# A change to a kernel

A Trainium2 kernel in raw Bass. Each change is traced through the code before it is run; then its result is given, and at the end why.

## The inputs

The reference program's inputs, by name, type and shape:

~~~text
x: float32 [32, 64, 128]
ctx_1024: float32 [32, 64, 128]
mask_SxS2_ik0: int32 [64, 64]
mask_Bx1x1xS2_if1: int32 [32, 1, 1, 64]
L0_xattn_sa_wq: float32 [128, 128]
L0_xattn_sa_bq: float32 [128]
L0_xattn_sa_wk: float32 [128, 128]
L0_xattn_sa_bk: float32 [128]
L0_xattn_sa_wv: float32 [128, 128]
L0_xattn_sa_bv: float32 [128]
L0_xattn_sa_wo: float32 [128, 128]
L0_xattn_sa_bo: float32 [128]
L0_xattn_ca_wq: float32 [128, 128]
L0_xattn_ca_bq: float32 [128]
L0_xattn_ca_wk: float32 [128, 128]
L0_xattn_ca_bk: float32 [128]
L0_xattn_ca_wv: float32 [128, 128]
L0_xattn_ca_bv: float32 [128]
L0_xattn_ca_wo: float32 [128, 128]
L0_xattn_ca_bo: float32 [128]
L0_xattn_ff_w1: float32 [128, 512]
L0_xattn_ff_b1: float32 [512]
L0_xattn_ff_w2: float32 [512, 128]
L0_xattn_ff_b2: float32 [128]
L0_xattn_g1: float32 [128]
L0_xattn_b1: float32 [128]
L0_xattn_g2: float32 [128]
L0_xattn_b2: float32 [128]
L0_xattn_g3: float32 [128]
L0_xattn_b3: float32 [128]
L0_ffn_Wr: float32 [128, 8]
L0_ffn_router_bias: float32 [8]
L0_ffn_Wg: float32 [4, 128, 64]
L0_ffn_Wu: float32 [4, 128, 64]
L0_ffn_Wd: float32 [4, 64, 128]
L0_ffn_conv_w: float32 [4, 1, 128]
L0_ffn_conv_b: float32 [128]
~~~

## The kernel

This version passes the check below. Parts that the changes do not touch are left out, as marked.

~~~python
from contextlib import ExitStack
import concourse.bass as bass
from concourse import mybir
F32 = mybir.dt.float32
BF16 = mybir.dt.bfloat16
I32 = mybir.dt.int32
U32 = mybir.dt.uint32
ALU = mybir.AluOpType
ACT = mybir.ActivationFunctionType
AX_X = mybir.AxisListType.X
P = 128
SEQ = 64
HEADS, DK = 16, 8
PAIRS = 2
TOK = PAIRS * P
BATCH = TOK // SEQ
ROWS = 4
HR = HEADS // ROWS
FF = 4
EXP, INNER = 4, 64
NE = 8
TAPS = 4
VW = DK + 1
NEG = -float(2 ** 100)
EPS = 1e-5
COLS = ["sa_bq", "sa_bk", "sa_bv", "ca_bq", "ca_bk", "ca_bv", "g1", "b1", "g2", "b2",
        "ff0", "ff1", "ff2", "ff3", "tap0", "tap1", "tap2", "tap3"]
ROWV = ["sa_bo", "g1", "b1", "ca_bo", "g2", "b2", "ff_b2", "g3", "b3", "conv_b"]
C_ID, C_HEAD, C_IOTA, C_PAIR, C_POW = 0, P, P + HR, P + HR + NE, P + HR + NE + P
C_END = C_POW + 2 * PAIRS
def program(nc, x, ctx, mask_self, mask_cross, wq_s, wk_s, wv_s, wo_s, wq_c, wk_c, wv_c, wo_c,
            w1, w2, wr, wg, wu, wd, cols_d, rows_d, rb_d, const_d, out):
    GROUPS = x.shape[0] * SEQ // TOK
    SCALE = float(DK) ** -0.5
    def by_group(a):
        return a.rearrange("b s d -> (b s) d").rearrange("(g p t) d -> g t p d", p=PAIRS, t=P)
    x_g, ctx_g, out_g = by_group(x), by_group(ctx), by_group(out)
    with ExitStack() as stack:
        def sb(name, shape, dt=F32):
            return stack.enter_context(nc.sbuf_tensor(name, shape, dt))
        def sem(name):
            return stack.enter_context(nc.semaphore(name))
        bank = [stack.enter_context(nc.psum_tensor(f"bank{i}", [P, 512], F32)) for i in range(8)]
        S_BANK, PT_BANK = bank[0:2], bank[2:4]
        O_BANK, PROJ, POST, FFB = bank[4:8]
        w = {"S": {}, "C": {}}
        for ph in "SC":
            for n in ("q", "k", "v", "o"):
                w[ph][n] = sb(f"w{n}_{ph}", [P, P])
        w1_sb = sb("w1_sb", [P, FF * P])
        w2_sb = sb("w2_sb", [P, FF, P])
        wr_sb = sb("wr_sb", [P, NE])
        wgu_sb = sb("wgu_sb", [P, 2, EXP, INNER])
        wd_sb = sb("wd_sb", [P, 2, P])
        cols = sb("cols", [P, len(COLS)])
        rows = sb("rows", [P, len(ROWV), P])
        rb = sb("rb", [P, NE])
        const = sb("const", [P, C_END])
        msk_s = sb("msk_s", [SEQ, SEQ], I32)
        msk_c = sb("msk_c", [2, GROUPS * PAIRS, SEQ], I32)
        neg_s = sb("neg_s", [SEQ, SEQ], BF16)
        neg_c = sb("neg_c", [2, GROUPS * PAIRS, SEQ], BF16)
        pick_s = sb("pick_s", [SEQ, P], BF16)
        pick_c = sb("pick_c", [2, P], BF16)
        bqs = sb("bqs", [P, 2])
        bkh = {ph: sb(f"bkh_{ph}", [P, HR]) for ph in "SC"}
        diag = sb("diag", [P, TAPS, P])
        res1_b = sb("res1_b", [P, P])
        res2_b = sb("res2_b", [P, P])
        ident = const[:, C_ID:C_ID + P]
        headmask = const[:, C_HEAD:C_HEAD + HR]
        iota8 = const[:, C_IOTA:C_IOTA + NE]
        def col(name):
            return cols[:, COLS.index(name):COLS.index(name) + 1]
        def row(name):
            return rows[:, ROWV.index(name), :]
# ... lines 77 to 81 left out
        xn = sb("xn", [P, PAIRS, P])
        src_fm = {"S": sb("xnT", [P, TOK]), "C": sb("x1T", [P, TOK])}
# ... lines 84 to 86 left out
        qz = {ph: sb(f"qz_{ph}", [P, ROWS, TOK]) for ph in "SC"}
        kbd = {ph: sb(f"kbd_{ph}", [P, HR, TOK]) for ph in "SC"}
        vbd = {ph: sb(f"vbd_{ph}", [P, BATCH, HEADS // 2, 2, VW]) for ph in "SC"}
# ... lines 90 to 92 left out
        rsum = {ph: sb(f"rsum_{ph}", [P, 2 * HEADS]) for ph in "SC"}
        o_tm = {ph: sb(f"o_tm_{ph}", [P, PAIRS, P]) for ph in "SC"}
        oT = {ph: sb(f"oT_{ph}", [P, TOK]) for ph in "SC"}
        LN = ("pre", "S", "C", "3", "4")
        y = {n: sb(f"y_{n}", [P, PAIRS, P]) for n in ("S", "C", "3")}
        z = {n: sb(f"z_{n}", [P, PAIRS, P]) for n in ("S", "C", "3", "4")}
        res = {n: sb(f"res_{n}", [P, PAIRS, P]) for n in ("S", "C", "3")}
# ... lines 100 to 108 left out
        z4T = sb("z4T", [P, BATCH, TAPS - 1 + SEQ])
# ... lines 110 to 122 left out
        th = sb("th", [P, PAIRS, EXP * INNER])
        sig = sb("sig", [P, PAIRS, EXP * INNER])
        hid = sb("hid", [P, PAIRS, EXP * INNER])
# ... lines 126 to 128 left out
        pass_r = sb("pass_r", [P, PAIRS, P])
        rest = sb("rest", [P, PAIRS, P])
        y_out = sb("y_out", [P, PAIRS, P])
        small_loaded = sem("small_loaded")
        proj_loaded, ffn_loaded, mix_loaded = sem("proj_loaded"), sem("ffn_loaded"), sem("mix_loaded")
        x_loaded, ctx_loaded, xres_loaded, stored = (sem(n) for n in
                                                     ("x_loaded", "ctx_loaded", "xres_loaded", "stored"))
        dve_setup, pool_setup, setup_step = sem("dve_setup"), sem("pool_setup"), sem("setup_step")
        def both(name):
            return {ph: sem(f"{name}_{ph}") for ph in "SC"}
        scores_done, max_done, shift_done, exp_done = (both(n) for n in ("scores", "max", "shift", "exp"))
        probT_done, probT_copied, pv_done = (both(n) for n in ("probT", "probTc", "pv"))
        qk_done, v_done, kbd_ready, vbd_ready = (both(n) for n in ("qk", "v", "kbd", "vbd"))
        osum_step, o_ready, oT_done, oT_ready = (both(n) for n in ("osum", "o", "oTps", "oT"))
        y_done = {n: sem(f"yps_{n}") for n in ("S", "C", "3")}
        y_ready = {n: sem(f"y_{n}r") for n in ("S", "C", "3")}
        res_step = {n: sem(f"res_step_{n}") for n in ("S", "C", "3")}
        res_ready = {n: sem(f"res_{n}r") for n in ("S", "C", "3")}
# ... lines 147 to 153 left out
        zT_ready = {n: sem(f"zT_{n}r") for n in LN}
        encT_done, encT_ready = sem("encTps"), sem("encT_ready")
# ... lines 156 to 161 left out
        th_ready = [sem("th0"), sem("th1")]
        gate_step = [sem("gate_step0"), sem("gate_step1")]
        hid_ready = [sem("hid0"), sem("hid1")]
        hidc_ready = [sem("hidc0"), sem("hidc1")]
        hidT_done, hidT_ready, acc_done = sem("hidTps"), sem("hidT_ready"), sem("acc")
        pass_ready, rest_ready, out_ready = sem("pass_r_sem"), sem("rest_sem"), sem("out_sem")
        def live(g):
            return not isinstance(g, int) or 0 <= g < GROUPS
        def follows(g):
            return not isinstance(g, int) or g >= 1
        def slot(t, c):
            if c < 0:
                t, c = t - 1, c + 2 * ROWS
            return ("S", t, c) if c < ROWS else ("C", t - 1, c - ROWS)
# ... lines 176 to 181 left out
            return (other, ROWS * og + r + 3) if live(og) else None
        def parity(r):
            return r % 2
        PROJ_USES = [(kbd_ready["C"], -1), (vbd_ready["C"], -1), (hid_ready[1], -3), (kbd_ready["S"], 1),
                     (vbd_ready["S"], 1), (hidT_ready, -3)]
        POST_USES = [(encT_ready, -1), (zT_ready["S"], -1), (oT_ready["C"], -2), (y_ready["C"], -2),
                     (zT_ready["pre"], 1), (zT_ready["C"], -2), (oT_ready["S"], 0), (y_ready["S"], 0)]
        FFB_USES = [(y_ready["3"], -3), (out_ready, -4), (zT_ready["4"], -3), (er_ready, -3),
                    (hid_ready[0], -3), (h_ready[0], -2), (h_ready[1], -2)]
        def last_read(uses, n, t):
            for back in range(1, len(uses) + 1):
                m = n - back
                s, off = uses[m % len(uses)]
                g = t + off - (1 if m < 0 else 0)
                if live(g):
                    return s, g + 1
            return None
        def settle(eng):
            eng.wait_ge(small_loaded, 96)
        block = stack.enter_context(nc.Block())
        def run(eng, iteration):
            first, last = 4, GROUPS - 2
            for t in range(-1, first):
                iteration(t)
            with eng.Fori(first, last) as t:
                iteration(t)
            for t in range(last, GROUPS + 4):
                iteration(t)
        @block.sync
        def _(sp):
            def load_x(g):
                if follows(g):
                    sp.wait_ge(z_ready["pre"], g)
                sp.dma_start(x_tm[:], x_g[g]).then_inc(x_loaded, 16)
            def load_ctx(g):
                if follows(g):
                    sp.wait_ge(encT_done, g)
                sp.dma_start(ctx_tm[:], ctx_g[g]).then_inc(ctx_loaded, 16)
            def load_xres(g):
                if follows(g):
                    sp.wait_ge(xb3_ready, g)
                sp.dma_start(xres[:], x_g[g]).then_inc(xres_loaded, 16)
            load_x(0)
            sp.dma_start(const[:], const_d).then_inc(small_loaded, 16)
            sp.dma_start(cols[:], cols_d).then_inc(small_loaded, 16)
            for n, a in (("q", wq_s), ("k", wk_s), ("v", wv_s), ("o", wo_s)):
                sp.dma_start(w["S"][n][:], a).then_inc(proj_loaded, 16)
            sp.dma_start(msk_s[:], mask_self).then_inc(small_loaded, 16)
            sp.dma_start(msk_c[:], mask_cross.rearrange("(t b) i j k -> b t (i j k)", b=2)).then_inc(small_loaded, 16)
            sp.dma_start(rows[:].rearrange("p a m -> p (a m)"),
                         rows_d.broadcast_to([P, len(ROWV) * P])).then_inc(small_loaded, 16)
            sp.dma_start(rb[:], rb_d.broadcast_to([P, NE])).then_inc(small_loaded, 16)
            for n, a in (("q", wq_c), ("k", wk_c), ("v", wv_c), ("o", wo_c)):
                sp.dma_start(w["C"][n][:], a).then_inc(proj_loaded, 16)
            sp.dma_start(w1_sb[:], w1).then_inc(ffn_loaded, 16)
            sp.dma_start(w2_sb[:], w2.rearrange("(c p) n -> p c n", p=P)).then_inc(ffn_loaded, 16)
            sp.dma_start(wr_sb[:], wr).then_inc(mix_loaded, 16)
            sp.dma_start(wgu_sb[:, 0], wg.rearrange("e h i -> h e i")).then_inc(mix_loaded, 16)
            sp.dma_start(wgu_sb[:, 1], wu.rearrange("e h i -> h e i")).then_inc(mix_loaded, 16)
            sp.dma_start(wd_sb[:], wd.rearrange("(c e) i h -> (e i) c h", c=2)).then_inc(mix_loaded, 16)
            def iteration(t):
                if live(t - 4):
                    sp.wait_ge(out_ready, t - 3)
                    sp.dma_start(out_g[t - 4], y_out[:]).then_inc(stored, 16)
                if live(t - 3):
                    load_xres(t - 3)
                if live(t + 2):
                    load_x(t + 2)
                if live(t):
                    load_ctx(t)
            run(sp, iteration)
            sp.wait_ge(stored, 16 * GROUPS)
        @block.gpsimd
        def _(pool):
            for ph in "SC":
                nc.gpsimd.memset(qz[ph][:], 0.0)
                nc.gpsimd.memset(vbd[ph][:], 0.0)
            nc.gpsimd.memset(z4T[:], 0.0).then_inc(setup_step, 1)
            pool.wait_ge(setup_step, 1)
            for ph in "SC":
                nc.gpsimd.memset(vbd[ph][0:SEQ, :, :, 0, DK:VW], 1.0)
                nc.gpsimd.memset(vbd[ph][SEQ:P, :, :, 1, DK:VW], 1.0).then_inc(pool_setup, 1)
            pool.wait_ge(pool_setup, 2)
            pool.wait_ge(small_loaded, 96)
            nc.gpsimd.tensor_tensor(res1_b[:], row("b1"), row("ca_bo"), ALU.add)
            nc.gpsimd.tensor_tensor(res2_b[:], row("b2"), row("ff_b2"), ALU.add).then_inc(setup_step, 1)
            pool.wait_ge(setup_step, 2)
            def residual_self(g):
                pool.wait_ge(z_ready["pre"], g + 1)
                if follows(g):
                    pool.wait_ge(y_ready["S"], g)
                nc.gpsimd.tensor_tensor(res["S"][:], xn[:], pairs(row("sa_bo")), ALU.add).then_inc(res_ready["S"], 1)
            def residual(n, frm, gain, bias, g):
                pool.wait_ge(z_ready[frm], g + 1)
                if follows(g):
                    pool.wait_ge(y_ready[n], g)
                nc.gpsimd.tensor_tensor(res[n][:], z[frm][:], pairs(gain), ALU.mult).then_inc(res_step[n], 1)
                pool.wait_ge(res_step[n], g + 1)
                nc.gpsimd.tensor_tensor(res[n][:], res[n][:], pairs(bias), ALU.add).then_inc(res_ready[n], 1)
            def roots(n, g):
                if n in ("pre", "4"):
# ... lines 283 to 317 left out
            def add_passes(g):
                pool.wait_ge(pass_ready, g + 1)
                if follows(g):
                    pool.wait_ge(out_ready, g)
                nc.gpsimd.tensor_tensor(rest[:], pass_x[:], pass_r[:], ALU.add).then_inc(rest_ready, 1)
# ... lines 323 to 343 left out
                    weigh_hidden(t - 3)
                if live(t - 3):
                    add_passes(t - 3)
            run(pool, iteration)
        @block.vector
        def _(dve):
            def chain(s, g, n):
# ... lines 351 to 354 left out
                    ins.then_inc(s, 1)
                    dve.wait_ge(s, g * n + at[0])
                return link
            dve.wait_ge(small_loaded, 96)
            nc.vector.tensor_scalar(bqs[:, 0:1], col("sa_bq"), SCALE, None, ALU.mult)
            nc.vector.tensor_scalar(bqs[:, 1:2], col("ca_bq"), SCALE, None, ALU.mult)
            nc.vector.tensor_scalar(bkh["S"][:], headmask, col("sa_bk"), None, ALU.mult)
            nc.vector.tensor_scalar(bkh["C"][:], headmask, col("ca_bk"), None, ALU.mult)
            nc.vector.tensor_scalar(neg_s[:], msk_s[:], 0.0, NEG, ALU.is_equal, ALU.mult)
            nc.vector.tensor_scalar(neg_c[:], msk_c[:], 0.0, NEG, ALU.is_equal, ALU.mult)
            for b in range(2):
                nc.vector.tensor_copy(pick_s[:, b * SEQ:(b + 1) * SEQ], const[0:SEQ, 0:SEQ])
            nc.vector.tensor_copy(pick_c[:], const[0:2, C_PAIR:C_PAIR + P])
            for k in range(TAPS):
                last = nc.vector.tensor_scalar(diag[:, k, :], ident, col(f"tap{k}"), None, ALU.mult)
            last.then_inc(dve_setup, 1)
            def soften(t, c):
                ph, g, r = slot(t, c)
                if not live(g):
# ... lines 374 to 420 left out
            def heads_out(ph, g):
                o = O_BANK[:, 0:2 * HEADS * VW].rearrange("p (h c) -> p h c", c=VW)
                dve.wait_ge(pv_done[ph], ROWS * (g + 1))
                nc.vector.reciprocal(rsum[ph][:], o[:, :, DK]).then_inc(osum_step[ph], 1)
                dve.wait_ge(osum_step[ph], g + 1)
                if follows(g):
                    dve.wait_ge(oT_done[ph], g)
                nc.vector.tensor_tensor(
                    o_tm[ph][:].rearrange("p a (h d) -> p (a h) d", d=DK), o[:, :, 0:DK],
                    rsum[ph][:].rearrange("p (h d) -> p h d", d=1).broadcast_to([P, 2 * HEADS, DK]),
                    ALU.mult).then_inc(o_ready[ph], 1)
            def route(g):
# ... lines 433 to 460 left out
                if follows(g):
                    dve.wait_ge(hidc_ready[PAIRS - 1], g)
                link(nc.vector.tensor_tensor(
                    cw[:], chosen[:], wsum[:].rearrange("p (a m) -> p a m", m=1).broadcast_to([P, PAIRS, NE]), ALU.mult))
                nc.vector.tensor_scalar(cwh[:], cw[:, :, 0:EXP], 0.5, None, ALU.mult)
                nc.vector.tensor_tensor(c46[:], cw[:, :, EXP], cw[:, :, EXP + 2], ALU.add).then_inc(cw_ready, 1)
            def gate(g, p, psum):
                dve.wait_ge(th_ready[p], g + 1)
                nc.vector.scalar_tensor_tensor(out=sig[:, p], in0=th[:, p], scalar=1.0, in1=psum[:, 0:TOK],
                                               op0=ALU.add, op1=ALU.mult).then_inc(gate_step[p], 1)
                dve.wait_ge(gate_step[p], g + 1)
                if follows(g):
                    dve.wait_ge(hidc_ready[p], g)
                nc.vector.tensor_tensor(hid[:, p], psum[:, TOK:2 * TOK], sig[:, p], ALU.mult).then_inc(hid_ready[p], 1)
            def passes(g):
                dve.wait_ge(xnc_ready, g + 1)
                dve.wait_ge(cw_ready, g + 1)
                if follows(g):
                    dve.wait_ge(rest_ready, g)
                for p in range(PAIRS):
                    nc.vector.scalar_tensor_tensor(out=pass_x[:, p], in0=z["4"][:, p], scalar=c46[:, p:p + 1],
                                                   in1=xnc[:, p], op0=ALU.mult, op1=ALU.add)
                    last = nc.vector.tensor_scalar(pass_r[:, p], z["4"][:, p], 0.0, cw[:, p, EXP + 3:EXP + 4],
                                                   ALU.max, ALU.mult)
                last.then_inc(pass_ready, 1)
            def finish(g):
                dve.wait_ge(acc_done, g + 1)
                dve.wait_ge(rest_ready, g + 1)
                if follows(g):
                    dve.wait_ge(stored, 16 * g)
                nc.vector.tensor_tensor(y_out[:].rearrange("p a m -> p (a m)"), FFB[:, 0:TOK],
                                        rest[:].rearrange("p a m -> p (a m)"), ALU.add).then_inc(out_ready, 1)
            def iteration(t):
                soften(t, 0)
# ... lines 495 to 502 left out
                    normalise("3", y["3"], z["3"], t - 3, (xnew_ready,))
                if live(t - 2):
                    heads_out("C", t - 2)
                if live(t - 4):
                    finish(t - 4)
                soften(t, 2)
                if live(t + 1):
                    dve.wait_ge(x_loaded, 16 * (t + 2))
                    moments("pre", x_tm, t + 1)
                if live(t - 3):
                    dve.wait_ge(xnew_ready, t - 2)
                    moments("4", xnew, t - 3)
                soften(t, 3)
# ... lines 516 to 525 left out
                if live(t):
                    heads_out("S", t)
                if live(t - 3):
                    gate(t - 3, 1, PROJ)
                    gate(t - 3, 0, FFB)
                    route(t - 3)
                soften(t, 6)
                soften(t, 7)
                if live(t - 3):
                    passes(t - 3)
            run(dve, iteration)
        @block.scalar
        def _(act):
            nc.scalar.preload_act_table_set("exp_and_others")
            act.wait_ge(dve_setup, 1)
            act.wait_ge(pool_setup, 2)
            def exponentials(t, c):
                ph, g, r = slot(t, c)
                if not live(g):
                    return
                b, back = parity(c), two_back(ph, g, r)
                act.wait_ge(shift_done[ph], ROWS * g + r + 1)
                nc.scalar.activation(prob[:, b, :], prob[:, b, :], ACT.Exp).then_inc(exp_done[ph], 1)
            def copy_probT(t, c):
                ph, g, r = slot(t, c)
                if not live(g):
                    return
                b, back = parity(c), two_back(ph, g, r)
                act.wait_ge(probT_done[ph], ROWS * g + r + 1)
                if back:
                    act.wait_ge(pv_done[back[0]], back[1])
                nc.scalar.activation(probT[:, b, :], PT_BANK[b][:], ACT.Copy).then_inc(probT_copied[ph], 1)
            def queries_keys(ph, g):
                bias = bqs[:, 0:1] if ph == "S" else bqs[:, 1:2]
                act.wait_ge(qk_done[ph], g + 1)
                if follows(g):
                    act.wait_ge(scores_done[ph], ROWS * g)
                for r in range(ROWS):
                    rg = slice(32 * r, 32 * r + 32)
                    nc.scalar.activation(qz[ph][rg, r, :], PROJ[rg, 0:TOK], ACT.Identity, bias=bias[rg], scale=SCALE)
                for h in range(HR):
                    last = nc.scalar.activation(kbd[ph][:, h, :], PROJ[:, TOK:2 * TOK], ACT.Identity,
                                                bias=bkh[ph][:, h:h + 1], scale=headmask[:, h:h + 1])
                last.then_inc(kbd_ready[ph], 1)
            def values(ph, g):
                act.wait_ge(v_done[ph], g + 1)
                if follows(g):
                    act.wait_ge(pv_done[ph], ROWS * g)
                for h in range(2):
                    rng = slice(h * SEQ, (h + 1) * SEQ)
                    last = nc.scalar.activation(
                        vbd[ph][rng, :, :, h, 0:DK].rearrange("p b j d -> p (b j) d"),
                        PROJ[rng, 0:TOK].rearrange("p (b d) -> p b d", d=DK), ACT.Copy)
                last.then_inc(vbd_ready[ph], 1)
            def heads_fm(ph, g):
                act.wait_ge(oT_done[ph], g + 1)
                if follows(g):
                    act.wait_ge(y_done[ph], g)
                nc.scalar.activation(oT[ph][:], POST[:, 0:TOK], ACT.Identity,
                                     bias=col("sa_bv" if ph == "S" else "ca_bv")).then_inc(oT_ready[ph], 1)
            def to_fm(n, dst, g, used, gain=None, bias=None):
                act.wait_ge(zT_done[n], g + 1)
                for s in used:
                    if follows(g):
                        act.wait_ge(s, g)
                if gain is None:
                    nc.scalar.activation(dst[:], POST[:, 0:TOK], ACT.Copy).then_inc(zT_ready[n], 1)
# ... lines 593 to 600 left out
            def hidden(half, g):
                act.wait_ge(h_done[half], g + 1)
                if follows(g):
                    act.wait_ge(y_done["3"], g)
                for c in range(2):
                    last = nc.scalar.activation(hT[:, 2 * half + c, :], FFB[:, c * TOK:(c + 1) * TOK], ACT.Relu,
                                                bias=col(f"ff{2 * half + c}"))
                last.then_inc(h_ready[half], 1)
# ... lines 609 to 614 left out
            def router_exp(g):
# ... lines 616 to 618 left out
                nc.scalar.activation(e_r[:].rearrange("p a m -> p (a m)"), FFB[:, 0:PAIRS * NE], ACT.Exp,
                                     scale=-1.0).then_inc(er_ready, 1)
            def gate_tanh(g, p, psum):
                act.wait_ge(gu_done[p], g + 1)
                if follows(g):
                    act.wait_ge(hid_ready[p], g)
                nc.scalar.activation(th[:, p], psum[:, 0:TOK], ACT.Tanh, scale=0.5).then_inc(th_ready[p], 1)
            def hidden_fm(g):
                act.wait_ge(hidT_done, g + 1)
                if follows(g):
                    act.wait_ge(acc_done, g)
                nc.scalar.activation(hidT[:].rearrange("p a c t -> p (a c t)"), PROJ[:], ACT.Copy).then_inc(hidT_ready, 1)
            def iteration(t):
                copy_probT(t, -1)
                exponentials(t, 0)
                if live(t - 1):
                    context_fm(t - 1)
                copy_probT(t, 0)
                exponentials(t, 1)
                if live(t - 1):
                    to_fm("S", src_fm["C"], t - 1, (qk_done["C"],), "g1", "b1")
                copy_probT(t, 1)
                exponentials(t, 2)
                if live(t - 1):
                    queries_keys("C", t - 1)
                if live(t - 2):
                    heads_fm("C", t - 2)
                copy_probT(t, 2)
                exponentials(t, 3)
                if live(t - 1):
                    values("C", t - 1)
                copy_probT(t, 3)
                exponentials(t, 4)
                if live(t - 3):
                    mixture_fm(t - 3)
# ... lines 654 to 665 left out
                if live(t):
                    heads_fm("S", t)
                if live(t + 1):
                    queries_keys("S", t + 1)
                if live(t - 2):
                    hidden(0, t - 2)
                copy_probT(t, 6)
                exponentials(t, 7)
                if live(t + 1):
                    values("S", t + 1)
                if live(t - 2):
                    hidden(1, t - 2)
                if live(t - 3):
                    hidden_fm(t - 3)
            run(act, iteration)
        @block.tensor
        def _(pe):
            mm = nc.tensor.matmul
            pe.wait_ge(small_loaded, 96)
            pe.wait_ge(dve_setup, 1)
            def scores(t, c):
                ph, g, r = slot(t, c)
                if not live(g):
                    return
                s, back = S_BANK[parity(c)], two_back(ph, g, r)
                if ph == "C":
                    settle(pe)
                if back:
                    pe.wait_ge(shift_done[back[0]], back[1])
# ... lines 695 to 724 left out
            def heads(t, c):
# ... lines 726 to 747 left out
                last.then_inc(pv_done[ph], 1)
            def attend(t, c):
                scores(t, c)
                turn_probs(t, c - 1)
                heads(t, c - 2)
# ... lines 753 to 755 left out
                last.then_inc(s, 1)
            def project_qk(ph, g, t, use):
                if isinstance(t, int):
                    pe.wait_ge(proj_loaded, 128)
                read = last_read(PROJ_USES, use, t)
                if read:
                    pe.wait_ge(*read)
                pe.wait_ge(zT_ready["pre" if ph == "S" else "S"], g + 1)
                if ph == "C":
                    pe.wait_ge(encT_ready, g + 1)
                mm(PROJ[:, 0:TOK], w[ph]["q"][:], src_fm[ph][:], start=True, stop=True)
                mm(PROJ[:, TOK:2 * TOK], w[ph]["k"][:], kv_fm[ph][:], start=True, stop=True).then_inc(qk_done[ph], 1)
            def project_v(ph, g, t, use):
                read = last_read(PROJ_USES, use, t)
                if read:
                    pe.wait_ge(*read)
                wv = w[ph]["v"][:].rearrange("p (j h d) -> p h j d", h=2, d=DK)
                for b in range(BATCH):
                    for h in range(2):
                        last = mm(PROJ[h * SEQ:(h + 1) * SEQ, b * SEQ:(b + 1) * SEQ].rearrange("p (j d) -> p j d", d=DK),
                                  kv_fm[ph][:, b * SEQ:(b + 1) * SEQ], wv[:, h], start=True, stop=True)
                last.then_inc(v_done[ph], 1)
            def heads_to_fm(ph, g, t, use):
                read = last_read(POST_USES, use, t)
                if read:
                    pe.wait_ge(*read)
                pe.wait_ge(o_ready[ph], g + 1)
                transpose_pairs(POST, o_tm[ph], oT_done[ph])
            def output_product(ph, g, t, use):
                read = last_read(POST_USES, use, t)
                if read:
                    pe.wait_ge(*read)
                pe.wait_ge(oT_ready[ph], g + 1)
                for p in range(PAIRS):
                    last = mm(POST[:, p * P:(p + 1) * P], oT[ph][:, p * P:(p + 1) * P], w[ph]["o"][:],
                              start=True, stop=True)
                last.then_inc(y_done[ph], 1)
            def z_to_fm(n, src, dst, uses, g, t, use):
                read = last_read(uses, use, t)
                if read:
                    pe.wait_ge(*read)
                pe.wait_ge(z_ready[n], g + 1)
                transpose_pairs(dst, src, zT_done[n])
# ... lines 799 to 847 left out
            def hidden_to_fm(g, t, use):
                read = last_read(PROJ_USES, use, t)
                if read:
                    pe.wait_ge(*read)
                for p in range(PAIRS):
                    pe.wait_ge(hidc_ready[p], g + 1)
                    for c in range(2):
                        last = nc.tensor.transpose(PROJ[:, (2 * p + c) * P:(2 * p + c + 1) * P],
                                                   hidc[:, p, c * P:(c + 1) * P], ident)
                last.then_inc(hidT_done, 1)
# ... lines 858 to 872 left out
            def iteration(t):
                attend(t, 0)
                if live(t - 3):
                    ffn_out(t - 3, t, 0)
                if live(t - 1):
                    context_to_fm(t - 1, t, 0)
                attend(t, 1)
                if live(t - 4):
                    mix(t - 4, t, 1)
                if live(t - 1):
                    z_to_fm("S", z["S"], POST, POST_USES, t - 1, t, 1)
                attend(t, 2)
                if live(t - 1):
                    project_qk("C", t - 1, t, 0)
                if live(t - 2):
                    heads_to_fm("C", t - 2, t, 2)
                attend(t, 3)
                if live(t - 1):
                    project_v("C", t - 1, t, 1)
                if live(t - 2):
                    output_product("C", t - 2, t, 3)
                attend(t, 4)
                if live(t - 3):
                    z_to_fm("4", z["4"], FFB, FFB_USES, t - 3, t, 2)
                if live(t + 1):
                    z_to_fm("pre", xn, POST, POST_USES, t + 1, t, 4)
                attend(t, 5)
                if live(t - 3):
                    logits(t - 3, t, 3)
                    gate_up(1, PROJ, PROJ_USES, t - 3, t, 2)
                    gate_up(0, FFB, FFB_USES, t - 3, t, 4)
                if live(t - 2):
                    z_to_fm("C", z["C"], POST, POST_USES, t - 2, t, 5)
                attend(t, 6)
                if live(t):
                    heads_to_fm("S", t, t, 6)
                if live(t + 1):
                    project_qk("S", t + 1, t, 3)
                if live(t - 2):
                    ffn_in(0, t - 2, t, 5)
                attend(t, 7)
                if live(t + 1):
                    project_v("S", t + 1, t, 4)
                if live(t):
                    output_product("S", t, t, 7)
                if live(t - 2):
                    ffn_in(1, t - 2, t, 6)
                if live(t - 3):
                    hidden_to_fm(t - 3, t, 5)
            run(pe, iteration)
def constants():
    import numpy as np
# ... lines 925 to 934 left out
def kernel(**inputs):
# ... lines 936 to 953 left out
    for name, a in arrays.items():
        arrays[name] = a = np.ascontiguousarray(a)
        args[name] = nc.dram_tensor(name, a.shape, mybir.dt.from_np(a.dtype), kind="ExternalInput").ap()
    args["out"] = nc.dram_tensor("out", i["x"].shape, F32, kind="ExternalOutput").ap()
# ... lines 958 to 961 left out
~~~

## The check

Each version is built for the chip and then run in the instruction-level simulator with its race detector on. The run must end, and the outputs must be finite and agree with the reference within bounds. A version can fail by a data race, a semaphore race, a deadlock, NaN or inf, wrong values, a read of memory that it has not written, or a refusal by the build. The simulator fills memory that was never written with NaN and refuses most reads of bytes that still belong to an earlier tile.

## Change 1, to the kernel above

~~~diff
--- before.py
+++ after.py
@@ -43,6 +43,7 @@
         bank = [stack.enter_context(nc.psum_tensor(f"bank{i}", [P, 512], F32)) for i in range(8)]
         S_BANK, PT_BANK = bank[0:2], bank[2:4]
         O_BANK, PROJ, POST, FFB = bank[4:8]
+        V_HALF = POST[:, TOK:2 * TOK]
         w = {"S": {}, "C": {}}
         for ph in "SC":
             for n in ("q", "k", "v", "o"):
@@ -129,13 +130,14 @@
         pass_r = sb("pass_r", [P, PAIRS, P])
         rest = sb("rest", [P, PAIRS, P])
         y_out = sb("y_out", [P, PAIRS, P])
-        small_loaded = sem("small_loaded")
-        proj_loaded, ffn_loaded, mix_loaded = sem("proj_loaded"), sem("ffn_loaded"), sem("mix_loaded")
+        first_loaded, mask_loaded, rows_loaded = sem("first_loaded"), sem("mask_loaded"), sem("rows_loaded")
+        ffn_loaded, mix_loaded = sem("ffn_loaded"), sem("mix_loaded")
         x_loaded, ctx_loaded, xres_loaded, stored = (sem(n) for n in
                                                      ("x_loaded", "ctx_loaded", "xres_loaded", "stored"))
         dve_setup, pool_setup, setup_step = sem("dve_setup"), sem("pool_setup"), sem("setup_step")
         def both(name):
             return {ph: sem(f"{name}_{ph}") for ph in "SC"}
+        proj_loaded = both("proj_loaded")
         scores_done, max_done, shift_done, exp_done = (both(n) for n in ("scores", "max", "shift", "exp"))
         probT_done, probT_copied, pv_done = (both(n) for n in ("probT", "probTc", "pv"))
         qk_done, v_done, kbd_ready, vbd_ready = (both(n) for n in ("qk", "v", "kbd", "vbd"))
@@ -182,8 +184,8 @@
             return (other, ROWS * og + r + 3) if live(og) else None
         def parity(r):
             return r % 2
-        PROJ_USES = [(kbd_ready["C"], -1), (vbd_ready["C"], -1), (hid_ready[1], -3), (kbd_ready["S"], 1),
-                     (vbd_ready["S"], 1), (hidT_ready, -3)]
+        PROJ_USES = [(hidT_ready, -4), (kbd_ready["C"], -1), (hid_ready[1], -3), (kbd_ready["S"], 1)]
+        V_USES = [(vbd_ready["C"], -1), (vbd_ready["S"], 1)]
         POST_USES = [(encT_ready, -1), (zT_ready["S"], -1), (oT_ready["C"], -2), (y_ready["C"], -2),
                      (zT_ready["pre"], 1), (zT_ready["C"], -2), (oT_ready["S"], 0), (y_ready["S"], 0)]
         FFB_USES = [(y_ready["3"], -3), (out_ready, -4), (zT_ready["4"], -3), (er_ready, -3),
@@ -197,7 +199,7 @@
                     return s, g + 1
             return None
         def settle(eng):
-            eng.wait_ge(small_loaded, 96)
+            eng.wait_ge(first_loaded, 32)
         block = stack.enter_context(nc.Block())
         def run(eng, iteration):
             first, last = 4, GROUPS - 2
@@ -222,30 +224,21 @@
                     sp.wait_ge(xb3_ready, g)
                 sp.dma_start(xres[:], x_g[g]).then_inc(xres_loaded, 16)
             load_x(0)
-            sp.dma_start(const[:], const_d).then_inc(small_loaded, 16)
-            sp.dma_start(cols[:], cols_d).then_inc(small_loaded, 16)
-            for n, a in (("q", wq_s), ("k", wk_s), ("v", wv_s), ("o", wo_s)):
-                sp.dma_start(w["S"][n][:], a).then_inc(proj_loaded, 16)
-            sp.dma_start(msk_s[:], mask_self).then_inc(small_loaded, 16)
-            sp.dma_start(msk_c[:], mask_cross.rearrange("(t b) i j k -> b t (i j k)", b=2)).then_inc(small_loaded, 16)
-            sp.dma_start(rows[:].rearrange("p a m -> p (a m)"),
-                         rows_d.broadcast_to([P, len(ROWV) * P])).then_inc(small_loaded, 16)
-            sp.dma_start(rb[:], rb_d.broadcast_to([P, NE])).then_inc(small_loaded, 16)
+            sp.dma_start(cols[:], cols_d).then_inc(first_loaded, 16)
+            for n, a in (("k", wk_s), ("o", wo_s)):
+                sp.dma_start(w["S"][n][:], a).then_inc(proj_loaded["S"], 16)
+            sp.dma_start(msk_c[:], mask_cross.rearrange("(t b) i j k -> b t (i j k)", b=2)).then_inc(mask_loaded, 16)
+            sp.dma_start(rb[:], rb_d.broadcast_to([P, NE])).then_inc(rows_loaded, 16)
+            load_x(1)
             for n, a in (("q", wq_c), ("k", wk_c), ("v", wv_c), ("o", wo_c)):
-                sp.dma_start(w["C"][n][:], a).then_inc(proj_loaded, 16)
-            sp.dma_start(w1_sb[:], w1).then_inc(ffn_loaded, 16)
-            sp.dma_start(w2_sb[:], w2.rearrange("(c p) n -> p c n", p=P)).then_inc(ffn_loaded, 16)
-            sp.dma_start(wr_sb[:], wr).then_inc(mix_loaded, 16)
-            sp.dma_start(wgu_sb[:, 0], wg.rearrange("e h i -> h e i")).then_inc(mix_loaded, 16)
-            sp.dma_start(wgu_sb[:, 1], wu.rearrange("e h i -> h e i")).then_inc(mix_loaded, 16)
-            sp.dma_start(wd_sb[:], wd.rearrange("(c e) i h -> (e i) c h", c=2)).then_inc(mix_loaded, 16)
+                sp.dma_start(w["C"][n][:], a).then_inc(proj_loaded["C"], 16)
             def iteration(t):
                 if live(t - 4):
                     sp.wait_ge(out_ready, t - 3)
                     sp.dma_start(out_g[t - 4], y_out[:]).then_inc(stored, 16)
                 if live(t - 3):
                     load_xres(t - 3)
-                if live(t + 2):
+                if live(t + 2) and not (isinstance(t, int) and t < 0):
                     load_x(t + 2)
                 if live(t):
                     load_ctx(t)
@@ -253,19 +246,23 @@
             sp.wait_ge(stored, 16 * GROUPS)
         @block.gpsimd
         def _(pool):
-            for ph in "SC":
-                nc.gpsimd.memset(qz[ph][:], 0.0)
-                nc.gpsimd.memset(vbd[ph][:], 0.0)
-            nc.gpsimd.memset(z4T[:], 0.0).then_inc(setup_step, 1)
-            pool.wait_ge(setup_step, 1)
-            for ph in "SC":
+            def clear(ph, zeros, step):
+                for buf in zeros:
+                    last = nc.gpsimd.memset(buf[:], 0.0)
+                last.then_inc(setup_step, 1)
+                pool.wait_ge(setup_step, step)
                 nc.gpsimd.memset(vbd[ph][0:SEQ, :, :, 0, DK:VW], 1.0)
                 nc.gpsimd.memset(vbd[ph][SEQ:P, :, :, 1, DK:VW], 1.0).then_inc(pool_setup, 1)
-            pool.wait_ge(pool_setup, 2)
-            pool.wait_ge(small_loaded, 96)
-            nc.gpsimd.tensor_tensor(res1_b[:], row("b1"), row("ca_bo"), ALU.add)
-            nc.gpsimd.tensor_tensor(res2_b[:], row("b2"), row("ff_b2"), ALU.add).then_inc(setup_step, 1)
-            pool.wait_ge(setup_step, 2)
+            def late_setup():
+                clear("C", (qz["C"], vbd["C"], z4T), 2)
+                pool.wait_ge(pool_setup, 2)
+                pool.wait_ge(rows_loaded, 32)
+                nc.gpsimd.tensor_tensor(res1_b[:], row("b1"), row("ca_bo"), ALU.add)
+                nc.gpsimd.tensor_tensor(res2_b[:], row("b2"), row("ff_b2"), ALU.add).then_inc(setup_step, 1)
+                pool.wait_ge(setup_step, 3)
+            clear("S", (qz["S"], vbd["S"]), 1)
+            pool.wait_ge(pool_setup, 1)
+            pool.wait_ge(first_loaded, 32)
             def residual_self(g):
                 pool.wait_ge(z_ready["pre"], g + 1)
                 if follows(g):
@@ -344,6 +341,8 @@
                     weigh_hidden(t - 3)
                 if live(t - 3):
                     add_passes(t - 3)
+                if isinstance(t, int) and t == -1:
+                    late_setup()
             run(pool, iteration)
         @block.vector
         def _(dve):
@@ -355,19 +354,21 @@
                     ins.then_inc(s, 1)
                     dve.wait_ge(s, g * n + at[0])
                 return link
-            dve.wait_ge(small_loaded, 96)
+            dve.wait_ge(first_loaded, 32)
             nc.vector.tensor_scalar(bqs[:, 0:1], col("sa_bq"), SCALE, None, ALU.mult)
             nc.vector.tensor_scalar(bqs[:, 1:2], col("ca_bq"), SCALE, None, ALU.mult)
             nc.vector.tensor_scalar(bkh["S"][:], headmask, col("sa_bk"), None, ALU.mult)
-            nc.vector.tensor_scalar(bkh["C"][:], headmask, col("ca_bk"), None, ALU.mult)
-            nc.vector.tensor_scalar(neg_s[:], msk_s[:], 0.0, NEG, ALU.is_equal, ALU.mult)
-            nc.vector.tensor_scalar(neg_c[:], msk_c[:], 0.0, NEG, ALU.is_equal, ALU.mult)
-            for b in range(2):
-                nc.vector.tensor_copy(pick_s[:, b * SEQ:(b + 1) * SEQ], const[0:SEQ, 0:SEQ])
-            nc.vector.tensor_copy(pick_c[:], const[0:2, C_PAIR:C_PAIR + P])
-            for k in range(TAPS):
-                last = nc.vector.tensor_scalar(diag[:, k, :], ident, col(f"tap{k}"), None, ALU.mult)
-            last.then_inc(dve_setup, 1)
+            nc.vector.tensor_scalar(bkh["C"][:], headmask, col("ca_bk"), None, ALU.mult).then_inc(dve_setup, 1)
+            def late_setup():
+                for b in range(2):
+                    nc.vector.tensor_copy(pick_s[:, b * SEQ:(b + 1) * SEQ], const[0:SEQ, 0:SEQ])
+                nc.vector.tensor_copy(pick_c[:], const[0:2, C_PAIR:C_PAIR + P])
+                for k in range(TAPS):
+                    nc.vector.tensor_scalar(diag[:, k, :], ident, col(f"tap{k}"), None, ALU.mult)
+                dve.wait_ge(mask_loaded, 32)
+                nc.vector.tensor_scalar(neg_s[:], msk_s[:], 0.0, NEG, ALU.is_equal, ALU.mult)
+                nc.vector.tensor_scalar(neg_c[:], msk_c[:], 0.0, NEG, ALU.is_equal, ALU.mult).then_inc(dve_setup, 1)
+                dve.wait_ge(rows_loaded, 32)
             def soften(t, c):
                 ph, g, r = slot(t, c)
                 if not live(g):
@@ -464,14 +465,17 @@
                     cw[:], chosen[:], wsum[:].rearrange("p (a m) -> p a m", m=1).broadcast_to([P, PAIRS, NE]), ALU.mult))
                 nc.vector.tensor_scalar(cwh[:], cw[:, :, 0:EXP], 0.5, None, ALU.mult)
                 nc.vector.tensor_tensor(c46[:], cw[:, :, EXP], cw[:, :, EXP + 2], ALU.add).then_inc(cw_ready, 1)
-            def gate(g, p, psum):
-                dve.wait_ge(th_ready[p], g + 1)
-                nc.vector.scalar_tensor_tensor(out=sig[:, p], in0=th[:, p], scalar=1.0, in1=psum[:, 0:TOK],
-                                               op0=ALU.add, op1=ALU.mult).then_inc(gate_step[p], 1)
-                dve.wait_ge(gate_step[p], g + 1)
-                if follows(g):
-                    dve.wait_ge(hidc_ready[p], g)
-                nc.vector.tensor_tensor(hid[:, p], psum[:, TOK:2 * TOK], sig[:, p], ALU.mult).then_inc(hid_ready[p], 1)
+            def gates(g, psums):
+                for p in (1, 0):
+                    dve.wait_ge(th_ready[p], g + 1)
+                    nc.vector.scalar_tensor_tensor(out=sig[:, p], in0=th[:, p], scalar=1.0, in1=psums[p][:, 0:TOK],
+                                                   op0=ALU.add, op1=ALU.mult).then_inc(gate_step[p], 1)
+                for p in (1, 0):
+                    dve.wait_ge(gate_step[p], g + 1)
+                    if follows(g):
+                        dve.wait_ge(hidc_ready[p], g)
+                    nc.vector.tensor_tensor(hid[:, p], psums[p][:, TOK:2 * TOK], sig[:, p],
+                                            ALU.mult).then_inc(hid_ready[p], 1)
             def passes(g):
                 dve.wait_ge(xnc_ready, g + 1)
                 dve.wait_ge(cw_ready, g + 1)
@@ -503,12 +507,12 @@
                     normalise("3", y["3"], z["3"], t - 3, (xnew_ready,))
                 if live(t - 2):
                     heads_out("C", t - 2)
-                if live(t - 4):
-                    finish(t - 4)
                 soften(t, 2)
                 if live(t + 1):
                     dve.wait_ge(x_loaded, 16 * (t + 2))
                     moments("pre", x_tm, t + 1)
+                if live(t - 4):
+                    finish(t - 4)
                 if live(t - 3):
                     dve.wait_ge(xnew_ready, t - 2)
                     moments("4", xnew, t - 3)
@@ -526,19 +530,32 @@
                 if live(t):
                     heads_out("S", t)
                 if live(t - 3):
-                    gate(t - 3, 1, PROJ)
-                    gate(t - 3, 0, FFB)
-                    route(t - 3)
+                    gates(t - 3, (FFB, PROJ))
                 soften(t, 6)
                 soften(t, 7)
                 if live(t - 3):
+                    route(t - 3)
                     passes(t - 3)
+                if isinstance(t, int) and t == -1:
+                    late_setup()
             run(dve, iteration)
         @block.scalar
         def _(act):
-            nc.scalar.preload_act_table_set("exp_and_others")
-            act.wait_ge(dve_setup, 1)
-            act.wait_ge(pool_setup, 2)
+            def load_weights():
+                act.dma_start(const[:], const_d).then_inc(first_loaded, 16)
+                act.dma_start(w["S"]["q"][:], wq_s).then_inc(proj_loaded["S"], 16)
+                act.dma_start(w["S"]["v"][:], wv_s).then_inc(proj_loaded["S"], 16)
+                act.dma_start(msk_s[:], mask_self).then_inc(mask_loaded, 16)
+                act.dma_start(rows[:].rearrange("p a m -> p (a m)"),
+                              rows_d.broadcast_to([P, len(ROWV) * P])).then_inc(rows_loaded, 16)
+                nc.scalar.preload_act_table_set("exp_and_others")
+                act.dma_start(w1_sb[:], w1).then_inc(ffn_loaded, 16)
+                act.dma_start(w2_sb[:], w2.rearrange("(c p) n -> p c n", p=P)).then_inc(ffn_loaded, 16)
+                act.dma_start(wr_sb[:], wr).then_inc(mix_loaded, 16)
+                act.dma_start(wgu_sb[:, 0], wg.rearrange("e h i -> h e i")).then_inc(mix_loaded, 16)
+                act.dma_start(wgu_sb[:, 1], wu.rearrange("e h i -> h e i")).then_inc(mix_loaded, 16)
+                act.dma_start(wd_sb[:], wd.rearrange("(c e) i h -> (e i) c h", c=2)).then_inc(mix_loaded, 16)
+            load_weights()
             def exponentials(t, c):
                 ph, g, r = slot(t, c)
                 if not live(g):
@@ -555,7 +572,10 @@
                 if back:
                     act.wait_ge(pv_done[back[0]], back[1])
                 nc.scalar.activation(probT[:, b, :], PT_BANK[b][:], ACT.Copy).then_inc(probT_copied[ph], 1)
-            def queries_keys(ph, g):
+            def queries(ph, g):
+                if isinstance(g, int) and g == 0:
+                    act.wait_ge(dve_setup, 1)
+                    act.wait_ge(pool_setup, 1 if ph == "S" else 2)
                 bias = bqs[:, 0:1] if ph == "S" else bqs[:, 1:2]
                 act.wait_ge(qk_done[ph], g + 1)
                 if follows(g):
@@ -563,6 +583,7 @@
                 for r in range(ROWS):
                     rg = slice(32 * r, 32 * r + 32)
                     nc.scalar.activation(qz[ph][rg, r, :], PROJ[rg, 0:TOK], ACT.Identity, bias=bias[rg], scale=SCALE)
+            def keys(ph, g):
                 for h in range(HR):
                     last = nc.scalar.activation(kbd[ph][:, h, :], PROJ[:, TOK:2 * TOK], ACT.Identity,
                                                 bias=bkh[ph][:, h:h + 1], scale=headmask[:, h:h + 1])
@@ -575,7 +596,7 @@
                     rng = slice(h * SEQ, (h + 1) * SEQ)
                     last = nc.scalar.activation(
                         vbd[ph][rng, :, :, h, 0:DK].rearrange("p b j d -> p (b j) d"),
-                        PROJ[rng, 0:TOK].rearrange("p (b d) -> p b d", d=DK), ACT.Copy)
+                        V_HALF[rng, :].rearrange("p (b d) -> p b d", d=DK), ACT.Copy)
                 last.then_inc(vbd_ready[ph], 1)
             def heads_fm(ph, g):
                 act.wait_ge(oT_done[ph], g + 1)
@@ -631,6 +652,8 @@
             def iteration(t):
                 copy_probT(t, -1)
                 exponentials(t, 0)
+                if live(t - 4):
+                    hidden_fm(t - 4)
                 if live(t - 1):
                     context_fm(t - 1)
                 copy_probT(t, 0)
@@ -640,10 +663,12 @@
                 copy_probT(t, 1)
                 exponentials(t, 2)
                 if live(t - 1):
-                    queries_keys("C", t - 1)
+                    queries("C", t - 1)
                 if live(t - 2):
                     heads_fm("C", t - 2)
                 copy_probT(t, 2)
+                if live(t - 1):
+                    keys("C", t - 1)
                 exponentials(t, 3)
                 if live(t - 1):
                     values("C", t - 1)
@@ -666,28 +691,29 @@
                 if live(t):
                     heads_fm("S", t)
                 if live(t + 1):
-                    queries_keys("S", t + 1)
-                if live(t - 2):
-                    hidden(0, t - 2)
+                    queries("S", t + 1)
                 copy_probT(t, 6)
                 exponentials(t, 7)
                 if live(t + 1):
+                    keys("S", t + 1)
+                if live(t - 2):
+                    hidden(0, t - 2)
+                if live(t + 1):
                     values("S", t + 1)
                 if live(t - 2):
                     hidden(1, t - 2)
-                if live(t - 3):
-                    hidden_fm(t - 3)
             run(act, iteration)
         @block.tensor
         def _(pe):
             mm = nc.tensor.matmul
-            pe.wait_ge(small_loaded, 96)
-            pe.wait_ge(dve_setup, 1)
+            pe.wait_ge(first_loaded, 32)
             def scores(t, c):
                 ph, g, r = slot(t, c)
                 if not live(g):
                     return
                 s, back = S_BANK[parity(c)], two_back(ph, g, r)
+                if isinstance(g, int) and g == 0:
+                    pe.wait_ge(dve_setup, 2)
                 if ph == "C":
                     settle(pe)
                 if back:
@@ -756,7 +782,7 @@
                 last.then_inc(s, 1)
             def project_qk(ph, g, t, use):
                 if isinstance(t, int):
-                    pe.wait_ge(proj_loaded, 128)
+                    pe.wait_ge(proj_loaded[ph], 64)
                 read = last_read(PROJ_USES, use, t)
                 if read:
                     pe.wait_ge(*read)
@@ -766,13 +792,16 @@
                 mm(PROJ[:, 0:TOK], w[ph]["q"][:], src_fm[ph][:], start=True, stop=True)
                 mm(PROJ[:, TOK:2 * TOK], w[ph]["k"][:], kv_fm[ph][:], start=True, stop=True).then_inc(qk_done[ph], 1)
             def project_v(ph, g, t, use):
-                read = last_read(PROJ_USES, use, t)
-                if read:
-                    pe.wait_ge(*read)
+                if isinstance(t, int):
+                    pe.wait_ge(proj_loaded[ph], 64)
+                read = last_read(V_USES, use, t)
+                if read:
+                    pe.wait_ge(*read)
+                pe.wait_ge(zT_ready["pre"] if ph == "S" else encT_ready, g + 1)
                 wv = w[ph]["v"][:].rearrange("p (j h d) -> p h j d", h=2, d=DK)
                 for b in range(BATCH):
                     for h in range(2):
-                        last = mm(PROJ[h * SEQ:(h + 1) * SEQ, b * SEQ:(b + 1) * SEQ].rearrange("p (j d) -> p j d", d=DK),
+                        last = mm(V_HALF[h * SEQ:(h + 1) * SEQ, b * SEQ:(b + 1) * SEQ].rearrange("p (j d) -> p j d", d=DK),
                                   kv_fm[ph][:, b * SEQ:(b + 1) * SEQ], wv[:, h], start=True, stop=True)
                 last.then_inc(v_done[ph], 1)
             def heads_to_fm(ph, g, t, use):
@@ -876,19 +905,20 @@
                     ffn_out(t - 3, t, 0)
                 if live(t - 1):
                     context_to_fm(t - 1, t, 0)
+                if live(t - 4):
+                    hidden_to_fm(t - 4, t, 0)
                 attend(t, 1)
+                if live(t - 1):
+                    z_to_fm("S", z["S"], POST, POST_USES, t - 1, t, 1)
+                    project_v("C", t - 1, t, 0)
+                attend(t, 2)
+                if live(t - 1):
+                    project_qk("C", t - 1, t, 1)
+                if live(t - 2):
+                    heads_to_fm("C", t - 2, t, 2)
                 if live(t - 4):
                     mix(t - 4, t, 1)
-                if live(t - 1):
-                    z_to_fm("S", z["S"], POST, POST_USES, t - 1, t, 1)
-                attend(t, 2)
-                if live(t - 1):
-                    project_qk("C", t - 1, t, 0)
-                if live(t - 2):
-                    heads_to_fm("C", t - 2, t, 2)
                 attend(t, 3)
-                if live(t - 1):
-                    project_v("C", t - 1, t, 1)
                 if live(t - 2):
                     output_product("C", t - 2, t, 3)
                 attend(t, 4)
@@ -912,13 +942,11 @@
                     ffn_in(0, t - 2, t, 5)
                 attend(t, 7)
                 if live(t + 1):
-                    project_v("S", t + 1, t, 4)
+                    project_v("S", t + 1, t, 1)
                 if live(t):
                     output_product("S", t, t, 7)
                 if live(t - 2):
                     ffn_in(1, t - 2, t, 6)
-                if live(t - 3):
-                    hidden_to_fm(t - 3, t, 5)
             run(pe, iteration)
 def constants():
     import numpy as np
~~~

### Trace

1. Hunks in order.
- `V_HALF = POST[:, TOK:2 * TOK]`: columns 256..511 of bank 6.
- `small_loaded` becomes `first_loaded`, `mask_loaded`, `rows_loaded`; `proj_loaded` becomes one per phase.
- `PROJ_USES` drops to four entries; `V_USES` is new.
- `settle` waits `first_loaded >= 32`.
- SP keeps cols, wk_s, wo_s, msk_c, rb and the C weights; `load_x(1)` moves before the loop and is skipped at t = -1.
- Pool: `clear("S")` up front, `late_setup` after iteration -1.
- DVE: setup split, `dve_setup` counts to 2; `gate` becomes `gates`; `finish` and `route` move later.
- ACT: issues the other loads; `queries_keys` is split; `values` reads `V_HALF`; `hidden_fm` moves to group t-4.
- PE: new waits; `project_v` writes `V_HALF`; `hidden_to_fm`, `project_v("C")` and `mix` move.

2. Load counts. `first_loaded`: cols (SP) and const (ACT), 32. `mask_loaded`: msk_c and msk_s, 32. `rows_loaded`: rb and rows, 32. `proj_loaded["S"]`: k, o, q, v, 64. `proj_loaded["C"]`: four loads, 64. Every printed wait asks for the full total, which only all the loads together can supply. The ACT queue is a legal HWDGE issuer for plain copies, and no load casts.

3. Can the early `load_x(1)` block SP? `follows(1)` holds, so SP runs `sp.wait_ge(z_ready["pre"], 1)`. That comes from group 0 in iteration -1 and needs `x_loaded >= 16`, `first_loaded >= 32` and Pool's `roots`, whose body is left out. All of SP's loads for those waits are issued earlier, and the C weights behind the wait are first needed at t = 1. The printed lines show no cycle.

4. Who orders `rows` before Pool's first read? The old Pool prologue had `pool.wait_ge(small_loaded, 96)`, which covered `rows`. It now has `pool.wait_ge(first_loaded, 32)`, and `rows_loaded >= 32` is waited only in `late_setup`, at the end of iteration -1. `residual_self(g)` reads `row("sa_bo")` after `z_ready["pre"] >= g + 1`. If it is called for group t+1, group 0 runs in iteration -1, ahead of that wait; the DVE side reaches its own `rows_loaded` wait only after iteration -1 as well. The call site in Pool's `iteration` is left out, so this stays open. The same holds for any row read in `normalise("pre")`.

5. Late setup counts. Pool: `setup_step` goes 1, 2, 3 and `pool_setup` goes 1, 2, matching the waits. `queries("S", 0)` waits `dve_setup >= 1` and `pool_setup >= 1`; `queries("C", 0)` waits `pool_setup >= 2`. `values(ph, 0)` follows `queries(ph, 0)` on ACT, so the `vbd` memsets are covered. `scores` for g = 0 first runs at t = 0 and waits `dve_setup >= 2`, which DVE posts after its iteration -1. PE's iteration -1 needs neither increment. `pick_s`, `pick_c` and `diag` are written before the instruction that carries the second increment, on the in-order DVE queue.

6. PROJ order. PE now uses PROJ as `hidden_to_fm` (0), `project_qk("C")` (1), `gate_up(1)` (2), `project_qk("S")` (3). At t = 5: use 0 waits `kbd_ready["S"] >= 6` (g = 5+1-1 = 5), posted by `keys("S", 5)` in iteration 4. Use 1 waits `hidT_ready >= 2`, posted by `hidden_fm(1)` early in ACT's iteration 5. Use 2 waits `kbd_ready["C"] >= 5`, use 3 waits `hid_ready[1] >= 3`. `keys` follows `queries` on ACT, so `kbd_ready` covers both reads. At the tail, t = GROUPS+3, use 0 falls back to `hid_ready[1] >= GROUPS`, the last reader. PROJ is ordered.

7. `V_HALF` against its own readers. `project_v("C", t-1, t, 0)` waits `vbd_ready["S"] >= t+1`, and `project_v("S", t+1, t, 1)` waits `vbd_ready["C"] >= t`. The writes and reads of columns 256..511 alternate correctly by address.

8. `V_HALF` against the lower half of the same bank. The Trainium skill, page "PSUM — Partial Sum Buffer", states that two engines on the same bank and quadrant at once raise a collision even at disjoint columns, and that PSUM must be guarded by bank, not by address. `POST_USES` has no entry for `V_HALF`, and `V_USES` has none for `POST[:, 0:TOK]`.

Take t = 1. PE runs `z_to_fm("S", z["S"], POST, ...)`, which ends in `transpose_pairs(dst, src, zT_done[n])`, and goes directly to `project_v("C", 0, 1, 0)`. Its waits are `proj_loaded["C"] >= 64`, `vbd_ready["S"] >= 2` and `encT_ready >= 1`. ACT posts `vbd_ready["S"] = 2` in iteration 0 and `encT_ready` belongs to `context_fm(0)`, both before `to_fm("S")` in ACT's order. PE never waits on `zT_ready["S"]` here. ACT's `to_fm("S", ...)` is released by `act.wait_ge(zT_done[n], g + 1)` and reads POST; the printed branch reads `POST[:, 0:TOK]` on all 128 partitions, and the gain branch is left out. Meanwhile the eight matmuls write `V_HALF` on partitions 0..63 and 64..127, all four quadrants. Nothing orders the PE write against the ACT read in bank 6.

9. An earlier instance, t = 0, on printed lines only. PE runs `heads_to_fm("S", 0)` into POST, later `project_v("S", 1, 0, 1)`. Its `last_read(V_USES, 1, 0)`: entry 0 gives g = -1, not live; entry 1 gives g = 0, so it waits `vbd_ready["S"] >= 1`, posted in iteration -1, and `zT_ready["pre"] >= 2`. ACT's `heads_fm("S", 0)` reads `POST[:, 0:TOK]`. PE's waits between the two are in `project_qk("S", 1)` and `attend(0, 7)`; the latter's `heads(0, 5)` is slot ("C", -1), not live, and the bodies are left out. No printed wait on `oT_ready["S"]` precedes `project_v`.

Next, `output_product("S", 0)` writes `POST[:, 0:256]` after `oT_ready["S"] >= 1`, while ACT's `values("S", 1)` reads `V_HALF` after `v_done["S"] >= 2`. `output_product` does not wait on `vbd_ready["S"]`, and `values` does not wait on `y_done["S"]`. Both are released at about the same point, and they share bank 6. DVE's read of that product can also overlap `values`, with no wait between the two readers.

10. `start=True` in the shared bank. Each printed POST matmul is a single `start=True, stop=True` group, so clearing the written-bits loses no partial sum.

11. Remaining moves. In `gates`, `psums = (FFB, PROJ)` keeps p = 1 on PROJ and p = 0 on FFB, each with its `gate_step` wait. `route` now follows `gates`: `gate_up(0)` waits `er_ready` by `FFB_USES`, which ACT posts, so no cycle through `route` is printed. `mix(t-4)` follows `hidden_to_fm(t-4)`, and `finish(t-4)` waits `acc_done`; `soften(t, 2)` now precedes it, which suits `mix` sitting after `attend(t, 2)`. FFB order stays `ffn_out` (0), `mix` (1), use 2.

12. Weighing. The semaphore counts and the PROJ chain close. The `rows` read of step 4 is possible and would be a data race too. The unordered PE write and ACT read in bank 6 are present on printed lines from t = 0 (step 9) and recur on later trips (step 8). A pass would need the detector to guard PSUM by bytes only and step 4 to close in unseen lines. The forecast is a PSUM bank conflict on POST, reported as a data race.

Verdict before the run: it fails with a data race (chance of passing: 17 in 100).

### Result

The version failed with a data race.

~~~text
PsumBankConflict: PSUM bank conflict (core 0): Activation READ(bank6) and the earlier PE WRITE(bank6) both use PSUM bank 6, partitions 0-31, and nothing orders them: the earlier instruction is PE instruction #93 and engine Activation is only synchronized with PE instructions through #84.
Prior Instruction I-2887 :  PE Matmult out=[dt.float32@bank6_set+448:[[512, 64], [1, 64]]] in=[dt.float32@wv_S_set:[[128, 128], [16, 8], [1, 8]], dt.float32@xnT_set+192:[[256, 128], [1, 64]]] start_tensor_calc=True stop_tensor_calc=True tile_size=(128, 64) tile_position=(0, 0) 
Current Instruction I-1999 : ACT Activation wait:S[oTps_S]>=1 out=[dt.float32@oT_S_set:[[256, 128], [1, 256]]] in=[dt.float32@bank6_set:[[512, 128], [1, 256]], dt.float32@cols_set+2:[[18, 128], [1, 1]], 1, 0] func=ActivationFunctionType.Identity  update:S[oT_S]++1
~~~

## Trying a fix

Step 9 found it: I-1999 is `heads_fm("S", 0)` reading bank6; I-2887 is a `project_v("S", 1)` write at +448; Activation knows PE through #84, not #93. Every `V_HALF` use, step 8's included, needs a place in `POST_USES`, with `project_v("C")` after `heads_to_fm("C")`, matching ACT's order.

~~~diff
--- before.py
+++ after.py
@@ -186,7 +186,7 @@
             return r % 2
         PROJ_USES = [(hidT_ready, -4), (kbd_ready["C"], -1), (hid_ready[1], -3), (kbd_ready["S"], 1)]
-        V_USES = [(vbd_ready["C"], -1), (vbd_ready["S"], 1)]
-        POST_USES = [(encT_ready, -1), (zT_ready["S"], -1), (oT_ready["C"], -2), (y_ready["C"], -2),
-                     (zT_ready["pre"], 1), (zT_ready["C"], -2), (oT_ready["S"], 0), (y_ready["S"], 0)]
+        POST_USES = [(encT_ready, -1), (zT_ready["S"], -1), (oT_ready["C"], -2), (vbd_ready["C"], -1),
+                     (y_ready["C"], -2), (zT_ready["pre"], 1), (zT_ready["C"], -2), (oT_ready["S"], 0),
+                     (vbd_ready["S"], 1), (y_ready["S"], 0)]
         FFB_USES = [(y_ready["3"], -3), (out_ready, -4), (zT_ready["4"], -3), (er_ready, -3),
                     (hid_ready[0], -3), (h_ready[0], -2), (h_ready[1], -2)]
@@ -795,5 +795,5 @@
                 if isinstance(t, int):
                     pe.wait_ge(proj_loaded[ph], 64)
-                read = last_read(V_USES, use, t)
+                read = last_read(POST_USES, use, t)
                 if read:
                     pe.wait_ge(*read)
@@ -911,5 +911,4 @@
                 if live(t - 1):
                     z_to_fm("S", z["S"], POST, POST_USES, t - 1, t, 1)
-                    project_v("C", t - 1, t, 0)
                 attend(t, 2)
                 if live(t - 1):
@@ -920,11 +919,13 @@
                     mix(t - 4, t, 1)
                 attend(t, 3)
-                if live(t - 2):
-                    output_product("C", t - 2, t, 3)
+                if live(t - 1):
+                    project_v("C", t - 1, t, 3)
+                if live(t - 2):
+                    output_product("C", t - 2, t, 4)
                 attend(t, 4)
                 if live(t - 3):
                     z_to_fm("4", z["4"], FFB, FFB_USES, t - 3, t, 2)
                 if live(t + 1):
-                    z_to_fm("pre", xn, POST, POST_USES, t + 1, t, 4)
+                    z_to_fm("pre", xn, POST, POST_USES, t + 1, t, 5)
                 attend(t, 5)
                 if live(t - 3):
@@ -933,8 +934,8 @@
                     gate_up(0, FFB, FFB_USES, t - 3, t, 4)
                 if live(t - 2):
-                    z_to_fm("C", z["C"], POST, POST_USES, t - 2, t, 5)
+                    z_to_fm("C", z["C"], POST, POST_USES, t - 2, t, 6)
                 attend(t, 6)
                 if live(t):
-                    heads_to_fm("S", t, t, 6)
+                    heads_to_fm("S", t, t, 7)
                 if live(t + 1):
                     project_qk("S", t + 1, t, 3)
@@ -943,7 +944,7 @@
                 attend(t, 7)
                 if live(t + 1):
-                    project_v("S", t + 1, t, 1)
+                    project_v("S", t + 1, t, 8)
                 if live(t):
-                    output_product("S", t, t, 7)
+                    output_product("S", t, t, 9)
                 if live(t - 2):
                     ffn_in(1, t - 2, t, 6)
~~~

Each of the ten bank 6 uses now waits for the last live reader before it, so the PE writes and the ACT and DVE reads form one chain. The new risk is a deadlock: `output_product` now waits for `values`, which ACT reaches after `exponentials` 3 or 7, whose scores PE has already issued. That order closes on printed lines. The `rows` read of step 4, resting on a left-out call, remains the main doubt. Chance of passing: 82 in 100.

The patched version passed the check.

The run confirms that one chain over bank 6 closes without deadlock; the patched version was not run on a chip. The patch cures the fault. It gives up the early `project_v("C")` beside `z_to_fm("S")`; moving `values("C")` ahead of `heads_fm("C")` on ACT might keep it, untested. "That order closes on printed lines" is false: the bodies of `soften` and `turn_probs` are left out, so that part was a guess.

## Why change 1 failed

The deciding rule is from the Trainium skill, page "PSUM — Partial Sum Buffer": two engines on one bank and quadrant at once collide whatever columns they touch, with status 1004 and wrong reads. A chip would be harmed whenever the two overlap (not run). Before the change `project_v` wrote `PROJ`, ordered by `PROJ_USES`, and the users of `POST` were ordered by `POST_USES`, so each list covered its whole bank.

The trace in hindsight. Step 9 decided it, using the bank rule from step 8. It rested partly on the left-out bodies under `attend(0, 7)`; the message confirms that no wait there orders the pair. So "on printed lines" in steps 9 and 12 claimed too much. Step 8's pair also rested on a left-out branch, since `to_fm("S", ...)` is called with a gain.

The other bank 6 pairs were not reported. The patched version orders them too: `project_v("C", t - 1, t, 3)` waits on `oT_ready["C"]` once that group is live, and `output_product` waits on `vbd_ready` in both phases.

Step 4's doubt about `rows` rested on left-out lines; the patch leaves the `rows` waits as they were, and the patched version passed. Step 2's "no load casts", step 3 and step 11's `gate_up` wait also rested on unprinted code.

To carry over. When a matmul output moves into the free half of a PSUM bank already in use, check each of its writes and reads against every other engine's access to that bank and quadrant. A wait list covering only the new columns is not enough, unless other waits order the rest of the bank against them.
